# A change to a kernel

A Trainium2 kernel in Tile. Each change is traced through the code before it is run; then its result is given, and at the end why.

## The inputs

From the reference program:

~~~python
kernel_name = 'mk_gnn_resnorm_d1_gnn_r8_42d599'
_drawn_inputs = setup_inputs
def setup_inputs(seed: int=0):
    np.random.seed(seed)
    _w = jnp.asarray
    def _rec_inputs():
        import jax
        import jax.numpy as jnp
        _gk = jax.random.key(seed)
        x = -0.000202 + 1 * jax.random.normal(jax.random.fold_in(_gk, 1), (6250, 128), jnp.float32)
        src = jax.random.randint(jax.random.fold_in(_gk, 2), (100000,), 0, 6250, jnp.int32)
        dst = jnp.minimum((6250 * jax.random.uniform(jax.random.fold_in(_gk, 3), (100000,)) ** 2.0).astype(jnp.int32), 49999)
        _o = jnp.argsort(dst, stable=True)
        src = src[_o]
        dst = dst[_o]
        return (x, src, dst)
    x, src, dst = _rec_inputs()
    def _L0_gnn_setup():
        import jax, jax.numpy as jnp
        import numpy as np
        N_NODES = 6250
        N_EDGES = 100000
        NODE_DIM = 128
        HIDDEN = 256
        def _glorot(key, shape):
            fan_in, fan_out = (shape[0], shape[1])
            lim = np.sqrt(6.0 / (fan_in + fan_out)).astype(np.float32)
            return jax.random.uniform(key, shape, jnp.float32, -lim, lim)
        key = jax.random.key(seed)
        ks = jax.random.split(key, 12)
        node_features = jax.random.normal(ks[0], (N_NODES, NODE_DIM), jnp.float32)
        edge_index = jax.random.randint(ks[1], (2, N_EDGES), 0, N_NODES, jnp.int64)
        return {'node_features': node_features, 'edge_index': edge_index, 'Wm1': _glorot(ks[2], (2 * NODE_DIM, HIDDEN)), 'bm1': jnp.zeros((HIDDEN,), jnp.float32), 'Wm2': _glorot(ks[3], (HIDDEN, HIDDEN)), 'bm2': jnp.zeros((HIDDEN,), jnp.float32), 'Wm3': _glorot(ks[4], (HIDDEN, NODE_DIM)), 'bm3': jnp.zeros((NODE_DIM,), jnp.float32), 'Wn1': _glorot(ks[5], (2 * NODE_DIM, HIDDEN)), 'bn1': jnp.zeros((HIDDEN,), jnp.float32), 'Wn2': _glorot(ks[6], (HIDDEN, NODE_DIM)), 'bn2': jnp.zeros((NODE_DIM,), jnp.float32)}
    _L0_gnn_all = _L0_gnn_setup()
    _L0_gnn_in = {k: v for k, v in _L0_gnn_all.items() if k in ('Wm1', 'bm1', 'Wm2', 'bm2', 'Wm3', 'bm3', 'Wn1', 'bn1', 'Wn2', 'bn2')}
    del _L0_gnn_all
    return {'x': x, 'src': src, 'dst': dst, 'L0_gnn_Wm1': _L0_gnn_in['Wm1'], 'L0_gnn_bm1': _L0_gnn_in['bm1'], 'L0_gnn_Wm2': _L0_gnn_in['Wm2'], 'L0_gnn_bm2': _L0_gnn_in['bm2'], 'L0_gnn_Wm3': _L0_gnn_in['Wm3'], 'L0_gnn_bm3': _L0_gnn_in['bm3'], 'L0_gnn_Wn1': _L0_gnn_in['Wn1'], 'L0_gnn_bn1': _L0_gnn_in['bn1'], 'L0_gnn_Wn2': _L0_gnn_in['Wn2'], 'L0_gnn_bn2': _L0_gnn_in['bn2']}
def setup_inputs(seed=0):
    import zlib
    import numpy as np
    out = dict(_drawn_inputs(seed))
    spreads = {'L0_gnn_bm1': (0.0, 0.79),
     'L0_gnn_bm2': (0.0, 0.382),
     'L0_gnn_bm3': (0.0, 0.382),
     'L0_gnn_bn1': (0.0, 0.1),
     'L0_gnn_bn2': (0.0, 0.1)}
    factors = {}
    for name, (base, spread) in spreads.items():
        noise = np.random.default_rng([zlib.crc32(name.encode()), seed]).standard_normal(out[name].shape)
        drawn = base * np.exp(spread * noise) if base else spread * noise
        out[name] = jnp.asarray(drawn.astype(out[name].dtype))
    for name, factor in factors.items():
        out[name] = (out[name] * factor).astype(out[name].dtype)
    return out
~~~

## The kernel

This version passes the check below. Parts that the changes do not touch are left out, as marked.

~~~python
import math
from contextlib import ExitStack
import concourse.bass as bass
import concourse.tile as tile
from concourse import mybir
from concourse.bass import ds
from concourse.masks import make_identity
from concourse._compat import with_exitstack
F32 = mybir.dt.float32
BF16 = mybir.dt.bfloat16
I32 = mybir.dt.int32
AF = mybir.ActivationFunctionType
ALU = mybir.AluOpType
AX = mybir.AxisListType
ENG = mybir.EngineType
PSUM = bass.MemoryType.PSUM
DRAM = bass.MemoryType.DRAM
P = 128
EPS = 1e-5
NONE = 16384
WN = 32
WB = 21
LATE = 6
QUADS = 42 - LATE
HALVES = 54 - LATE
PAIRS = 80 - LATE
XS = 1
B_FIRST = 4
B_EARLY = 8
B_FROM = 10
# ... lines 31 to 48 left out
):
    nc = tc.nc
    N, D = x.shape
    E = src.shape[0]
    H = wm1.shape[1]
    HC = H // P
    GT = 4
    GE = GT * P
    HE = 2 * P
    NG = -(-E // GE)
    NGF = E // GE
    LAST = E - NGF * GE
    LT = -(-LAST // P)
    NT = -(-N // P)
    NTF = N // P
    NPAD = NT * P
    NQ = 2 * WN
    R = NG // 2
# ... lines 67 to 71 left out
    NACC = N + WN
    LE = LATE * 2 * GE
    GL = NG - 2 * LATE
    assert (E - LE) % 16 == 0 and GL % 4 == 0
    REGIONS = ((0, QUADS, GT), (QUADS, PAIRS, 2), (PAIRS, R - LATE, 1), (R - LATE, R - 2, GT), (R - 2, R, 2))
# ... lines 77 to 81 left out
    const = ctx.enter_context(tc.tile_pool(name="const", bufs=1))
    dram = ctx.enter_context(tc.tile_pool(name="dram", bufs=1, space=DRAM))
    srcT = const.tile([P, NG, GT], I32, name="srcT")
    srcX = const.tile([P, 2 * XS, GT], I32, name="srcX")
    srcP = const.tile([P, 4, GT], I32, name="srcP")
    dloc = const.tile([P, NG, GT], F32, name="dloc")
    starts_i = const.tile([WN + 1, NG * GT], I32, name="starts_i")
    tilei, uniti = starts_i[0:1], starts_i[WN:WN + 1]
    morei = const.tile([1, NG], I32, name="morei")
    again_i = const.tile([1, 1], I32, name="again_i")
    RT = 2 * GT
    least = const.tile([R, RT], F32, name="least")
    ints = const.tile([R, RT + 2], I32, name="ints")
    x_sb = const.tile([P, NT, D], F32, name="x_sb")
    xT = const.tile([P, NT * P], F32, name="xT")
    acc = const.tile([P, HC + 1, NACC], F32, name="acc")
    atab = dram.tile([NT * P, H], F32, name="atab")
    btab = dram.tile([NPAD, 3, H], BF16, name="btab")
    reltab = dram.tile([2, NG, HE], BF16, name="reltab")
    dpad = dram.tile([NG * GE], I32, name="dpad")
    basetab = dram.tile([NG * GT], F32, name="basetab")
    idle = const.tile([P, HE], BF16, name="idle")
    nc.vector.memset(idle, 0.0)
    ident = const.tile([P, P], F32, name="ident")
    make_identity(nc, ident)
    iota_n = const.tile([P, 1, WN], F32, name="iota_n")
    nc.gpsimd.iota(iota_n, pattern=[[0, 1], [1, WN]], base=0, channel_multiplier=0,
                   allow_small_or_imprecise_dtypes=True)
    iota_b = const.tile([P, 1, WN], F32, name="iota_b")
    nc.vector.tensor_copy(iota_b, iota_n)
    nc.vector.memset(iota_b[:, :, WB:], 4.0 * NONE)
    row_i = const.tile([P, 1], I32, name="row_i")
    nc.gpsimd.iota(row_i, pattern=[[0, 1]], base=0, channel_multiplier=1)
    in_pairs = const.tile([R, 1], F32, name="in_pairs")
    in_quads = const.tile([R, 1], F32, name="in_quads")
    in_halves = const.tile([R, 1], F32, name="in_halves")
    late = const.tile([R, 1], F32, name="late")
# ... lines 119 to 123 left out
    NB = 2 * P
    pieces = [(max(n0, WN), min(n0 + NB, N)) for n0 in range(0, N, NB)] + [(0, WN)]
    def due_row(n1):
        u = math.sqrt(n1 / N)
        return math.ceil((u + 5.5 * math.sqrt(u * (1 - u) / E)) * E / (2 * GE))
    assert due_row(WN) > LATE
    due = [min(due_row(n1), R) - LATE for _, n1 in pieces[:-1]] + [R]
    ended = const.tile([R, 1], F32, name="ended")
    nc.vector.memset(ended, 0.0)
    made = const.tile([R, 1], F32, name="made")
    nc.vector.tensor_scalar(made, row_i[:R], float(P), float(-P - WB - 1), op0=ALU.mult, op1=ALU.add)
    nc.vector.tensor_scalar(made, made, float(B_FIRST * P - WB - 1), float(N - 1), op0=ALU.max, op1=ALU.min)
    p_i = const.tile([P, 1], I32, name="p_i")
# ... lines 137 to 140 left out
    iota_p = const.tile([P, 1], F32, name="iota_p")
    past = const.tile([P, 1], F32, name="past")
# ... lines 143 to 145 left out
    row_of = const.tile([P, 1], F32, name="row_of")
# ... lines 147 to 152 left out
    eps = const.tile([P, 1], F32, name="eps")
    nc.vector.memset(eps, EPS)
    zero = const.tile([P, 1], F32, name="zero")
    nc.vector.memset(zero, 0.0)
    def load_rows(eng, t, edges):
        row = 2 * GE
        last = (E - LE) // row
        for r0, r1, e in ((0, last // 16 * 16, LE), (last // 16 * 16, last, LE + last // 16 * 16 * row), (R - LATE, R, 0)):
            eng.dma_start(t[r0:r1, :], edges[e:e + (r1 - r0) * row].rearrange("(r e) -> r e", e=row))
        eng.dma_start(t[last:last + 1, :E - LE - last * row], edges[LE + last * row:].rearrange("(r e) -> r e", r=1))
        assert last + 1 == R - LATE and 64 <= last
    w1 = const.tile([P, 2, H], F32, name="w1")
    w2 = const.tile([P, HC, H], F32, name="w2")
    w3 = const.tile([P, HC, D], F32, name="w3")
    b1 = const.tile([P, HC], F32, name="b1")
    b2 = const.tile([P, HC], F32, name="b2")
    nb2 = const.tile([P, 1, H], F32, name="nb2")
    b3 = const.tile([P, 1], F32, name="b3")
    b23 = const.tile([P, 1], F32, name="b23")
    bu1 = const.tile([P, HC], F32, name="bu1")
    wu1 = const.tile([P, 2, H], F32, name="wu1")
    wu2 = const.tile([P, HC, D], F32, name="wu2")
    bu2 = const.tile([P, 1, D], F32, name="bu2")
    x_flat = x_sb.rearrange("p t d -> p (t d)")
    NH = GT * (H + 1)
    h2s = [x_flat[:, k * NH:(k + 1) * NH].rearrange("p (j h) -> p j h", j=GT) for k in range(4)]
    SPARE = 4 * NH
# ... lines 180 to 183 left out
    def node_part(k, at, n):
        at = SPARE + k % 2 * 4 * NB + at * NB
        return x_flat[:, at:at + n * NB]
    acc_flat = acc.rearrange("p c n -> p (c n)")
    def scratch(at, n, p=P):
        return acc_flat[:p, at:at + n]
# ... lines 190 to 192 left out
    AT = 2 * NACC
    dst_f = scratch(AT + 5 * 2 * GE, 2 * GE, R).rearrange("r (s e) -> r s e", s=2)
    BT = 2 * GE * (XS + 1)
# ... lines 196 to 202 left out
        terms = bt[:, i:i + m]
# ... lines 204 to 212 left out
    def b_terms(t0, pbt, bt, rest):
        for last in (False, True):
            b_term(t0, pbt, bt, rest, last)
    def row_of_table(ap, n, k):
        return ap[:, :n * k].rearrange("o (r k) -> o r k", k=k)
    def first_rows():
        with nc.allow_non_contiguous_dma(reason="a few numbers a row"):
            nc.sync.dma_start(row_of_table(tilei, R, RT), ints[:, :RT])
    def more_rows():
        with nc.allow_non_contiguous_dma(reason="a few numbers a row"):
            u = 0
            for r0, r1, n in REGIONS:
                k = RT // n
                nc.sync.dma_start(row_of_table(uniti[:, u:], r1 - r0, k), ints[r0:r1, 0:RT:n])
                u += (r1 - r0) * k
            assert u == units
            nc.sync.dma_start(row_of_table(morei, R, 2), ints[:, RT:])
            nc.sync.dma_start(basetab.rearrange("(r k) -> r k", k=RT), least)
    edge = ExitStack()
    ld = edge.enter_context(tc.tile_pool(name="ld", bufs=4, side="right"))
    halves = [slice(h * NQ, (h + 1) * NQ) for h in range(2)]
    def places(q):
        rb = ld.tile([P, 4, HE], BF16, name="places", bufs=2)
        for h, half in enumerate(halves):
            rows = reltab[h, 4 * q:4 * q + 4].rearrange("(o g) e -> o g e", o=1)
            nc.sync.dma_start(rb[half], rows.to_broadcast([NQ, 4, HE]))
        return rb
    with tc.tile_pool(name="prep", bufs=1) as prep, tc.tile_pool(name="pp", bufs=3, space=PSUM) as pp, tc.tile_pool(
        name="pb", bufs=5, space=PSUM
    ) as pb:
        src_i, dst_i = (scratch(AT + k * 2 * GE, 2 * GE, R).bitcast(I32) for k in range(2))
        real, src_f, rel = (scratch(AT + k * 2 * GE, 2 * GE, R) for k in (2, 3, 4))
        assert AT + 6 * 2 * GE <= 3 * NACC
        tail = (E - LE) % (2 * GE)
        HEAD = 2 * XS * GT
        src_h = prep.tile([HEAD, P], I32, name="src_h")
        src_hf = prep.tile([HEAD, P], F32, name="src_hf")
        nc.vector.memset(src_i[64:, tail:], 0)
        nc.vector.memset(dst_i[64:, tail:], NONE)
        with tc.high_priority():
            nc.scalar.dma_start(w1, wm1.rearrange("(k p) h -> p k h", p=P))
            xb = x[:NTF * P, :].rearrange("(b p i) d -> p b i d", p=P, i=4)
            for i0 in (0, 2):
# ... lines 256 to 259 left out
            for n in (4, 8, 8, 8, 8, 8):
# ... lines 261 to 264 left out
                if t == 16:
                    load_rows(nc.sync, dst_i, dst)
                elif t == 32:
                    load_rows(nc.sync, src_i, src)
            assert t == NTF
            nc.sync.dma_start(x_sb[:N - NTF * P, NTF, :], x[NTF * P:, :])
        with nc.allow_non_contiguous_dma(reason="a bias, one value a partition"):
            nc.scalar.dma_start(b1, bm1.rearrange("(c p) -> p c", p=P))
        nc.sync.dma_start(nb2[:, 0, :], bm2.rearrange("(o h) -> o h", o=1).to_broadcast([P, H]))
        nc.sync.dma_start(w2, wm2.rearrange("(k p) h -> p k h", p=P))
        nc.vector.memset(xT[:, N:], 0.0)
        most = prep.tile([R, RT], F32, name="most")
        span_i = prep.tile([R, RT], I32, name="span_i")
        more = prep.tile([R, 2, RT], F32, name="more")
        offs = prep.tile([R, 2, RT], F32, name="offs")
        first_of = prep.tile([R, RT], F32, name="first_of")
        worst = prep.tile([R, 2, 2], F32, name="worst")
        def by_tile(ap):
            return ap.rearrange("r (k e) -> r k e", e=P)
        def index_work():
            nc.vector.tensor_reduce(least, by_tile(dst_i), AX.X, ALU.min)
            nc.vector.tensor_scalar(least, least, made, None, op0=ALU.min)
            yield
            nc.vector.scalar_tensor_tensor(real, dst_i, float(N), dst_i, op0=ALU.is_lt, op1=ALU.mult)
            yield
            nc.vector.tensor_reduce(most, by_tile(real), AX.X, ALU.max)
            yield
            nc.vector.tensor_tensor(most, most, least, op=ALU.max)
            nc.vector.tensor_sub(most, most, least)
            nc.vector.tensor_scalar(span_i, most, 5.0, 0.0, op0=ALU.subtract, op1=ALU.max)
            nc.vector.tensor_scalar(span_i, span_i, 4, None, op0=ALU.logical_shift_right)
            nc.vector.tensor_copy(more[:, 0], span_i)
            pair, quad = offs[:, 0], offs[:, 1]
# ... lines 298 to 301 left out
            nc.vector.tensor_tensor(quad.rearrange("r (k o) -> r k o", o=GT), first,
                                    first[:, :, :1].to_broadcast([R, 2, GT]), op=ALU.subtract)
            nc.vector.tensor_sub(quad, quad, pair)
            nc.vector.tensor_scalar(quad, quad, in_quads, None, op0=ALU.mult)
            nc.vector.scalar_tensor_tensor(quad, pair, in_pairs, quad, op0=ALU.mult, op1=ALU.add)
            nc.vector.tensor_scalar(pair, pair, in_halves, None, op0=ALU.mult)
            nc.vector.tensor_sub(first_of, least, pair)
            yield
            nc.vector.tensor_tensor(by_tile(rel.bitcast(BF16)[:, :2 * GE]), by_tile(dst_i),
                                    first_of.rearrange("r (k o) -> r k o", o=1).to_broadcast([R, RT, P]),
                                    op=ALU.subtract)
            nc.sync.dma_start(reltab.rearrange("h (r s) e -> r s h e", s=2),
                              rel.bitcast(BF16)[:, :2 * GE].rearrange("r (s h e) -> r s h e", s=2, h=2))
            yield
            for s in range(2):
                nc.vector.tensor_copy(src_f[:, s * GE:(s + 1) * GE].rearrange("r (u h e) -> r u h e", u=GT, h=2),
                                      src_i[:, s * GE:(s + 1) * GE].rearrange("r (h u e) -> r u h e", h=2, u=GT))
            yield
            over = more[:, 1]
            nc.vector.tensor_add(over, most, quad)
            nc.vector.tensor_add(first_of, most, pair)
            nc.vector.scalar_tensor_tensor(over, over, float(WB - WN), first_of, op0=ALU.add, op1=ALU.max)
            nc.vector.tensor_scalar(over, over, float(WB - 1), None, op0=ALU.subtract)
            nc.vector.scalar_tensor_tensor(over, quad, -1.0, over, op0=ALU.mult, op1=ALU.max)
            nc.vector.scalar_tensor_tensor(over, pair, -1.0, over, op0=ALU.mult, op1=ALU.max)
            nc.vector.tensor_scalar(first_of, least, ended, -1.0, op0=ALU.subtract, op1=ALU.mult)
            nc.vector.tensor_tensor(over, over, first_of, op=ALU.max)
            nc.vector.scalar_tensor_tensor(first_of, most, 1.0 - WN, least, op0=ALU.add, op1=ALU.add)
            nc.vector.scalar_tensor_tensor(over, first_of, late, over, op0=ALU.mult, op1=ALU.max)
            nc.vector.tensor_reduce(worst, more.rearrange("r t (s j) -> r t s j", s=2), AX.X, ALU.max)
            nc.vector.tensor_scalar(worst[:, 1], worst[:, 1], 0.0, 1.0, op0=ALU.max, op1=ALU.min)
            nc.vector.tensor_copy(ints[:, :RT], least)
            nc.vector.scalar_tensor_tensor(ints[:, RT:], worst[:, 0], 1.0, worst[:, 1], op0=ALU.add, op1=ALU.mult)
# ... lines 335 to 347 left out
        BLOCKS = -(-NT // 4)
        a_rows = [scratch(NACC + k * GT * H, GT * H).rearrange("p (i h) -> p i h", i=GT) for k in range(NACC // (GT * H))]
        def heads():
            ph = pp.tile([P, HEAD], F32, name="ph", tag="pp")
            nc.tensor.transpose(ph, src_hf, ident[:HEAD, :HEAD])
            nc.vector.tensor_copy(srcX.rearrange("p g j -> p (g j)"), ph)
            for g in range(2 * XS):
                for j in range(GT):
                    nc.gpsimd.indirect_dma_start(
                        out=x_rows[g][:, j, :], out_offset=None, in_=x[:, :],
                        in_offset=bass.IndirectOffsetOnAxis(ap=srcX[:, g, j:j + 1], axis=0))
        def products(t0, m, k):
            pbt = pb.tile([P, 2, H], F32, name="pbt")
            for a in range(m):
                nc.tensor.matmul(pbt[:, a, :], xT[:, (t0 + a) * P:(t0 + a + 1) * P], w1[:, k, :],
                                 start=True, stop=True)
            return pbt
        def a_table(t0, copy, rows):
            m = min(2, NT - t0)
            copy(rows[:, t0 % 4:t0 % 4 + m], products(t0, m, 0)[:, :m])
        def a_store(t0, rows):
            m = min(4, NT - t0)
            nc.sync.dma_start(atab[t0 * P:(t0 + m) * P, :].rearrange("(p i) h -> p i h", p=P), rows[:, :m])
        def turn(t0):
            m = min(4, NT - t0)
            pt = pp.tile([P, 4, P], F32, name="pt", tag="pp")
            for i in range(m):
                n = min(P, N - (t0 + i) * P)
                nc.tensor.transpose(pt[:, i, :n], x_sb[:n, t0 + i, :], ident[:n, :n])
            w = min(m * P, N - t0 * P)
            cut = 2 * P if t0 == 0 else w
            for copy, a, b in ((nc.scalar.copy, 0, cut), (nc.vector.tensor_copy, cut, w)):
                if a < b:
                    copy(xT[:, t0 * P + a:t0 * P + b], pt.rearrange("p i n -> p (i n)")[:, a:b])
        def source_columns(s):
            ps = pp.tile([P, GT, R], F32, name="ps", tag="pp")
            for j in range(GT):
                nc.tensor.transpose(ps[:, j, :], src_f[:, s * GE + j * P:s * GE + (j + 1) * P], ident[:R, :R])
            nc.vector.tensor_copy(srcT.rearrange("p (r s) j -> p s j r", s=2)[:, s], ps)
        def x_turn(g):
            px, xt = pp.tile([P, GT * P], F32, name="px", tag="pp"), x_turned[g % 2]
            for j in range(GT):
                nc.tensor.transpose(px[:, j * P:(j + 1) * P], x_rows[g][:, j, :], ident)
            (nc.vector.tensor_copy if g % 2 else nc.scalar.copy)(xt, px)
            return xt
        busy = pp.tile([P, 2, HE], F32, name="busy", tag="pp")
# ... lines 394 to 397 left out
        for k in range(4):
            nc.tensor.matmul(busy[:, k % 2], idle[:, :P], idle, start=True, stop=True)
        work = index_work()
        early = []
        for i in range(BLOCKS):
            tiles = range(4 * i, min(4 * i + 4, NT), 2)
            rows = a_rows[i % len(a_rows)]
            for n, t0 in enumerate(tiles):
                if n == (i == 0) and i + 1 < BLOCKS:
                    turn(4 * i + 4)
                a_table(t0, nc.vector.tensor_copy if n else nc.scalar.copy, rows)
            for _ in range(0 if i < 1 else 1):
                next(work, None)
            a_store(4 * i, rows)
            if i == BLOCKS - 5:
                first_rows()
            if BLOCKS - 4 <= i < BLOCKS - 2:
                source_columns(i - BLOCKS + 4)
            if BLOCKS - 7 <= i < BLOCKS - 5:
                t0, rest = (0, b_more) if i == BLOCKS - 7 else (2, b_last)
                early.append((t0, products(t0, 2, 1), b_first, rest))
                b_term(*early[-1], False)
            if i == BLOCKS - 5:
                first_places = places(0)
                for parts in early:
                    b_term(*parts, True)
        for _ in work:
            pass
        assert XS == 1 and B_FIRST == 4 and B_EARLY == 8
        xts = {g: x_turn(g) for g in range(2 * XS)}
        nc.vector.tensor_scalar(nb2, nb2, -1.0, None, op0=ALU.mult)
    def late_loads():
        nc.sync.dma_start(w3, wm3.rearrange("(k p) h -> p k h", p=P))
        nc.sync.dma_start(wu1, wn1.rearrange("(k p) h -> p k h", p=P))
        with nc.allow_non_contiguous_dma(reason="a bias, one value a partition"):
            nc.sync.dma_start(b2, bm2.rearrange("(c p) -> p c", p=P))
            nc.sync.dma_start(b3, bm3.rearrange("(c p) -> p c", p=P))
            nc.sync.dma_start(bu1, bn1.rearrange("(c p) -> p c", p=P))
        nc.sync.dma_start(wu2, wn2.rearrange("(k p) h -> p k h", p=P))
    with edge, tc.tile_pool(name="wk", bufs=2) as wk, tc.tile_pool(name="banks", bufs=8, space=PSUM) as banks:
        h2s.append(wk.tile([P, GT, H + 1], F32, name="h2_more", bufs=1))
        for t in h2s:
            nc.vector.memset(t[:, :, H:], 1.0)
        def bank():
            return banks.tile([P, 2, H], F32, name="bank")
        def flat_bank():
            return bank().rearrange("p t h -> p (t h)")
        def gather(idx):
            ag = ld.tile([P, GT, H], F32, name="rows")
            for j in range(GT):
                nc.gpsimd.indirect_dma_start(
                    out=ag[:, j, :], out_offset=None, in_=atab[:, :],
                    in_offset=bass.IndirectOffsetOnAxis(ap=idx[:, j:j + 1], axis=0))
            return ag
        def fetch(firsts, nk):
            bw = ld.tile([P, 2, H], BF16, name="terms", bufs=6)
            for j in range(0, len(firsts), 2 // nk):
                terms = btab[ds(firsts[j], WB + 1)].rearrange("n c h -> (n c) h")
                nc.sync.dma_start(bw[halves[j // 2], j % 2, :], terms[:NQ])
            return bw
        def hot_rows(rb):
            oht = wk.tile([P, 2, HE], BF16, name="oht")
            nc.vector.tensor_scalar(oht, rb, iota_p, None, op0=ALU.is_equal)
            return oht
        def hot_nodes(dl, ng, iota):
            oh = wk.tile([P, 2, GT, WN], F32, name="oh", bufs=6)
            nc.vector.tensor_tensor(oh[:, :ng].rearrange("p g j n -> p (g j) n"),
                                    iota.to_broadcast([P, ng * GT, WN]),
                                    dl.rearrange("p (j o) -> p j o", o=1).to_broadcast([P, ng * GT, WN]),
                                    op=ALU.is_equal)
            return oh
        def open_layer(ag, nt, xt=None):
            nh = nt // 2
            ph = [bank() for _ in range(nh)]
            for c in range(HC):
                if xt is not None:
                    for h in range(nh):
                        nc.tensor.matmul(ph[h][:, c, :], w1[:, 0, c * P:(c + 1) * P], xt[:, h * HE:(h + 1) * HE],
                                         start=(c == 0), stop=False, skip_group_check=True)
                    continue
                for u in range(GT):
                    for h in range(nh):
                        nc.tensor.matmul(ph[h][:, c, u * NQ:(u + 1) * NQ], ag[halves[h], u, c * P:(c + 1) * P],
                                         ident[halves[h], halves[h]], is_transpose=True,
                                         start=(c == 0 and u == 0), stop=False, skip_group_check=True)
            return ph
        def first_layer(ag, bw, oht, nt, nk, ph=None):
            nh = nt // 2
            if ph is None:
                ph = open_layer(ag, nt)
            n = HE // nk
            for c in range(HC):
                for k in range(nk):
                    for h in range(nh):
                        nc.tensor.matmul(ph[h][:, c, k * n:(k + 1) * n], bw[halves[h], k, c * P:(c + 1) * P],
                                         oht[halves[h], k * n:(k + 1) * n], start=False, stop=True,
                                         skip_group_check=True)
            h1 = wk.tile([P, HC, GE], F32, name="h1", bufs=3)
            for h in range(nh):
                for c in range(HC):
                    nc.scalar.activation(h1[:, c, h * HE:(h + 1) * HE], ph[h][:, c, :], AF.Relu, bias=b1[:, c:c + 1])
            return h1
        def second_layer(h1, h2, nt):
            for j0 in range(0, nt, 2):
                ph2 = bank()
                for j in range(j0, j0 + 2):
                    for c in range(HC):
                        nc.tensor.matmul(ph2[:, j - j0, :], h1[:, c, j * P:(j + 1) * P],
                                         w2[:, c, :], start=(c == 0), stop=(c == HC - 1))
                nc.vector.tensor_tensor(h2[:, j0:j0 + 2, :H], ph2, nb2.to_broadcast([P, 2, H]), op=ALU.max)
                if j0 == 0:
                    add_some()
        def sums(banks):
            pgs = []
            for windows in banks:
                pg = flat_bank()
                for t in range(max(map(len, windows))):
                    for w, tiles in enumerate(windows):
                        oh, h2 = tiles[t]
                        nc.tensor.matmul(pg[w * WN:(w + 1) * WN, :H + 1], oh, h2, start=(t == 0),
                                         stop=(t == len(tiles) - 1), skip_group_check=True)
                pgs.append(pg)
            return pgs
        def part_of(pgs, nts):
            part = wk.tile([P, 2, H + 1], F32, name="part", bufs=1)
            for i, (pg, nt) in enumerate(zip(pgs, nts)):
                nc.scalar.copy(part[:nt * WN, i], pg[:nt * WN, :H + 1])
            return part
        def turned(part, nts):
            pts = [flat_bank()[:, :2 * (HC + 1) * NQ].rearrange("p (g c q) -> p g c q", g=2, q=NQ) for _ in range(2)]
            for i, nt in enumerate(nts):
                for c in range(HC + 1):
                    for h in range(nt // 2):
                        rows = (part[halves[h], i, c * P:(c + 1) * P] if c < HC
                                else part[halves[h], i, H:].to_broadcast([NQ, P]))
                        nc.tensor.matmul(pts[h][:, i, c, :], rows, ident[halves[h], halves[h]], is_transpose=True,
                                         start=True, stop=True, skip_group_check=True)
            return pts
        adds = []
        def add_up(pts, firsts, nts):
            for h in range(2):
                for i in range(len(nts)):
                    for j in range(2 * h, min(2 * h + 2, nts[i])):
                        k = j % 2 * WN
                        adds.append((acc[:, :, ds(firsts[i][j], WN)], pts[h][:, i, :, k:k + WN]))
        def add_some(n=GT):
            for window, pt in adds[:n]:
                nc.vector.tensor_add(window, window, pt)
            del adds[:n]
        def load_bases(ap, n, engine):
            _, firsts = nc.values_load_multi_w_load_instructions(
                ap[:, :n], engines=(engine,), min_val=0, max_val=N - 1,
                skip_runtime_bounds_check_because="the least of a window's destinations, or that "
                "and further windows, held to the nodes")
            return list(firsts)
        NP = NG // 2
        NTS = [LT if g == GL - 1 else GT for g in range(NG)]
        st = {}
        def nk_of(g):
            return 1 if g < 2 * HALVES or g >= GL else 2
        def make_hot(p):
            ohts[p] = hot_rows(rels[p // 2][:, 2 * (p % 2):2 * (p % 2) + 2])
            make_nodes(p)
        def make_nodes(p):
            ohs[p] = hot_nodes(dloc[:, 2 * p:2 * p + 2, :].rearrange("p g j -> p (g j)"), 2, iota_n)
        def units_of(g):
            q, n = g // 2, wide_of[g]
            tiles = [(ohs[q][:, g % 2, j, :], h2s[g % len(h2s)][:, j, :]) for j in range(NTS[g])]
            return [tiles[j:j + n] for j in range(0, NTS[g], n)]
        PIECE = -(-NACC // 8)
        clears = [acc[:, c, k * PIECE:min((k + 1) * PIECE, NACC)] for c in reversed(range(HC + 1)) for k in range(8)]
        def clear(n):
            for k in range(n):
                if k % 2:
                    nc.scalar.copy(clears[0], zero.to_broadcast(list(clears[0].shape)))
                else:
                    nc.vector.memset(clears[0], 0.0)
                clears.pop(0)
        def shape_of(k):
            n0, n1 = pieces[k]
            n = 1 if n1 == N or n1 - n0 == WN else 2
            return n1 - n0, n, (n1 - n0) // n
        def strided(ap, k):
            w, n, r = shape_of(k)
            return ap.rearrange("p (n i) -> p i n", i=n)
        def x_of(k):
            n0, n1 = pieces[k]
            if n1 == N:
                return xT[:, n0:n1]
            at = n0 // (2 * NB) * 2 * NB
            part = slice((n0 - at) // 4, (n1 - at) // 4)
            if n1 - n0 == WN:
                return xT[:, at:at + 2 * NB].rearrange("p (q n) -> p q n", q=4)[:, :, part]
            return xT[:, at:at + 2 * NB].rearrange("p (j i n) -> p i j n", j=2, i=2)[:, :, :, part]
        def rows_of(tab, k):
            n0, n1 = pieces[k]
            return tab[n0:n1, :].rearrange("(p i) d -> p i d", i=shape_of(k)[1])
        def node_stage(k, apart):
            n0, n1 = pieces[k]
            w, n, r = shape_of(k)
            xr = wk.tile([P, 2, D], F32, name="xr")
# ... lines 599 to 627 left out
            for c in range(HC):
                nc.scalar.activation(u[:, c, :w], put[:, c, :w], AF.Relu, bias=bu1[:, c:c + 1])
            yield
            pot = flat_bank().rearrange("p (i d) -> p i d", d=D)
            for i in range(n):
                for c in range(HC):
                    nc.tensor.matmul(pot[:r, i, :], u[:, c, i * r:(i + 1) * r], wu2[:, c, :],
                                     start=(i == 0 and c == 0), stop=(c == HC - 1), skip_group_check=True)
            y = wk.tile([P, 2, D], F32, name="y")
            nc.vector.tensor_add(y[:r, :n], xr[:r, :n], pot[:r, :n])
            stats = wk.tile([P, 2, 6], F32, name="stats")
            mv = wk.tile([P, 2, 2], F32, name="mv")
# ... lines 640 to 642 left out
            sd = wk.tile([P, 2], F32, name="sd")
            nc.scalar.activation(sd[:r, :n], mv[:r, :n, 1], AF.Sqrt, bias=eps[:r])
            if apart:
                yield
            rs = wk.tile([P, 2], F32, name="rs")
            nc.vector.reciprocal(rs[:r, :n], sd[:r, :n])
            sh = wk.tile([P, 2], F32, name="sh")
            nc.vector.scalar_tensor_tensor(sh[:r, :n], mv[:r, :n, 0], -1.0, rs[:r, :n], op0=ALU.mult, op1=ALU.mult)
            for i in range(n):
                nc.scalar.activation(y[:r, i, :], y[:r, i, :], AF.Identity, bias=sh[:r, i:i + 1], scale=rs[:r, i:i + 1])
            yield
            nc.sync.dma_start(rows_of(out, k), y[:r, :n, :])
        def sources(g):
            return srcP[:, g % 4, :] if g > 4 and g % 2 else srcT[:, g, :]
        def pace(g):
            return srcP[:, g % 4, :], srcT[:, g, :]
        ohs, ohts, rels, jobs = {}, {}, {}, {}
        for r0, r1, n in REGIONS:
            m = GT if n == GT or n == 2 and r1 == PAIRS else 2
            for g in range(2 * r0, 2 * r1, m):
                jobs[g + m] = [range(k, k + min(n, m)) for k in range(g, g + m, n)]
        jobs[NG], jobs[NG + 1] = [[NG - 2]], [[NG - 1]]
        B_STEPS = B_FROM + 2 * (NT - B_EARLY) + 2
        added = {g: at + (3 if at < NG else 1) for at, gs in jobs.items() for k in gs for g in k}
        begins, step = {}, B_STEPS
        for k, r in enumerate(due):
            step = max(step, max(added[g] for g in range(min(2 * r, NG))))
            begins[step] = k
            step += 2
        assert max(begins) < NG + 7
        nodes, terms, rows = [], {}, {}
        def turn_sums(turning, at):
            if turning:
                part, gs, nws = turning
                firsts = [load_bases(uniti[0:1, unit_at[k]:unit_at[k] + n], n, ENG.DVE) for k, n in zip(gs, nws)]
                add_up(turned(part, nws), firsts, nws)
                if at > NG:
                    add_some(len(adds))
        def late_weights():
            late_loads()
            none = wk.tile([16, (NG * GE - E) // 16], I32, name="none", bufs=1)
            nc.vector.memset(none, NONE)
            for to, rows in ((dpad[E - LE:GL * GE], none), (dpad[:E - LE], dst[LE:]), (dpad[GL * GE:], dst[:LE])):
                nc.sync.dma_start(to.rearrange("(p e) -> p e", p=16),
                                  rows if rows is none else rows.rearrange("(p e) -> p e", p=16))
            nc.sync.dma_start(bu2[:, 0, :], bn2.rearrange("(o h) -> o h", o=1).to_broadcast([P, D]))
        def made_weights():
            most_more = wk.tile([1, 1], F32, name="most_more", bufs=1)
            nc.vector.tensor_reduce(most_more, morei, AX.X, ALU.max)
            nc.vector.tensor_scalar(again_i, most_more, 1.0, None, op0=ALU.min)
            pb3 = bank().rearrange("p t h -> p (t h)")[:, :1]
            for c in range(HC):
                nc.tensor.matmul(pb3, w3[:, c, :], b2[:, c:c + 1], start=(c == 0), stop=(c == HC - 1))
            nc.vector.tensor_add(b23, b3, pb3)
        turning = None
        rels[0] = first_places
        next_four = []
        def first_step():
            xts[0] = open_layer(None, NTS[0], xts[0])
            ohts[0] = hot_rows(rels[0][:, :2])
            for h in range(2):
                pd = flat_bank()[:, :GT * R].rearrange("p (j r) -> p j r", j=GT)
                for j in range(GT):
                    nc.tensor.transpose(pd[:, j, :], dst_f[:, h, j * P:(j + 1) * P], ident[:R, :R])
                nc.scalar.copy(dloc.rearrange("p (r s) j -> p s j r", s=2)[:, h], pd)
            make_nodes(0)
            for t0, rest in zip(range(B_FIRST, B_EARLY, 2), (b_more, b_last)):
                pbt = bank()
                for a in range(2):
                    nc.tensor.matmul(pbt[:, a, :], xT[:, (t0 + a) * P:(t0 + a + 1) * P], w1[:, 1, :],
                                     start=True, stop=True)
                next_four.append((t0, pbt, b_next, rest))
        def next_rows():
            for last in (False, True):
                for parts in next_four:
                    b_term(*parts, last)
        def node_step(k):
            if k in begins:
                nodes.append(node_stage(begins[k], begins[k] + 2 < len(pieces)))
            nodes[:] = [stage for stage in nodes if next(stage, nodes) is not nodes]
        def job_of(k, turning):
            if k in jobs:
                gs = jobs.pop(k)
                units_now = [[w for i in ks for w in units_of(i)] for ks in gs]
                nws = [len(u) for u in units_now]
                pgs = sums(units_now)
                turning = turn_sums(turning, k)
                turning = part_of(pgs, nws), [ks[0] for ks in gs], nws
            return turning
        for g in range(-4, NG + 14, 2):
            for i in range(g + 4, min(g + 6, NG)):
                terms[i] = fetch(load_bases(tilei[0:1, i * GT:(i + 1) * GT], NTS[i], ENG.SP), nk_of(i))
            if g < -2:
                continue
            if (g + 2) % 4 == 0 and g + 6 < NG:
                rels[(g + 6) // 4] = places((g + 6) // 4)
            if g < 0:
                continue
            if g >= NG:
                turning = turn_sums(turning, g)
            if g == 0:
                first_step()
            for k in (g, g + 1):
                if 1 <= k < NG:
                    xts[k] = open_layer(rows.pop(k, None), NTS[k], xts.get(k))
            for k in (g, g + 1):
                if k < NG:
                    s = st[k] = {}
                    s["h1"] = first_layer(None, terms.pop(k), ohts[k // 2][:, k % 2], NTS[k], nk_of(k), xts.pop(k))
                    if k == 0:
                        next_rows()
                    if k == 2:
                        nc.scalar.copy(*pace(5))
                    if 2 * XS <= k + 2 < NG:
                        rows[k + 2] = gather(sources(k + 2))
            if g + 2 < NG:
                make_hot(g // 2 + 1)
            if g < NG:
                turning = turn_sums(turning, g)
            for k in (g, g + 1):
                if k > NG + 1:
                    turning = turn_sums(turning, k)
                if 0 <= k - 1 < NG:
                    second_layer(st.pop(k - 1)["h1"], h2s[(k - 1) % len(h2s)], NTS[k - 1])
                if k < NG:
                    node_step(k)
                else:
                    turning = job_of(k, turning)
                if k % 2 == 0 and 2 <= k and k + 5 < NG:
                    nc.vector.tensor_copy(*pace(k + 5))
                if k >= NG:
# ... lines 774 to 780 left out
            t0 = B_EARLY + (g - B_FROM) // 2
            if g >= B_FROM and (g - B_FROM) % 4 == 0 and t0 < NT:
                pbt = bank()
                for a in range(min(2, NT - t0)):
                    nc.tensor.matmul(pbt[:, a, :], xT[:, (t0 + a) * P:(t0 + a + 1) * P], w1[:, 1, :],
                                     start=True, stop=True)
                b_terms(t0, pbt, b_rows, b_rest)
            if g == 18:
# ... lines 789 to 791 left out
            if g == NG + 2:
                with tc.high_priority():
                    again = nc.values_load(
                        again_i[0:1, 0:1], min_val=0, max_val=1,
                        skip_runtime_bounds_check_because="0 or 1, by its computation")
        assert not st and not adds and not jobs and not turning and not clears and not xts and not terms and not rows
        assert not nodes
        turns.close()
        order.close()
        dpad_row = dpad.rearrange("(o e) -> o e", o=1)
        with tc.If(again > 0, preferred_fallthrough_block=True, label="again"):
            with tc.For_i(0, NG, 1) as g:
# ... lines 804 to 806 left out
                dcol = wk.tile([P, GT], I32, name="dcol", bufs=1)
                bcol = wk.tile([P, GT], F32, name="bcol", bufs=1)
                dl = wk.tile([P, GT], F32, name="dl", bufs=1)
                db = wk.tile([P, HE], I32, name="db", bufs=1)
                with nc.allow_non_contiguous_dma(reason="a destination a partition"):
                    nc.sync.dma_start(dcol, dpad[ds(g * GE, GE)].rearrange("(j p) -> p j", p=P))
                for h, half in enumerate(halves):
                    nc.sync.dma_start(db[half], dpad_row[:, ds(g * GE + h * HE, HE)].to_broadcast([NQ, HE]))
                nc.sync.dma_start(bcol, basetab.rearrange("(o t) -> o t", o=1)[:, ds(g * GT, GT)].to_broadcast([P, GT]))
                nc.vector.tensor_sub(dl, dcol, bcol)
                with tc.For_i(0, more, 1):
                    idx = wk.tile([P, GT], I32, name="idx")
                    nc.vector.tensor_copy(idx, srcT[:, ds(g, 1), :].rearrange("p o j -> p (o j)"))
                    pbc = wk.tile([P, 2], F32, name="pbc")
                    for h, half in enumerate(halves):
                        nc.vector.tensor_scalar(pbc[half], bcol[half, 2 * h:2 * h + 2], iota_p[half], None, op0=ALU.add)
                    ti = wk.tile([1, GT], I32, name="ti")
                    nc.vector.tensor_scalar_min(ti, tilei[0:1, ds(g * GT, GT)], float(N - 1))
                    ag, bw = gather(idx), fetch(load_bases(ti, GT, ENG.SP), 2)
                    oht = wk.tile([P, 2, HE], BF16, name="oht")
                    for k in range(2):
                        nc.vector.tensor_scalar(oht[:, 0, k * P:(k + 1) * P], db[:, k * P:(k + 1) * P], pbc[:, k:k + 1],
                                                None, op0=ALU.is_equal)
                    oh = hot_nodes(dl, 1, iota_b)
                    h1 = first_layer(ag, bw, oht[:, 0], GT, 2)
                    second_layer(h1, h2s[0], GT)
                    part = part_of(sums([[[(oh[:, 0, j, :], h2s[0][:, j, :])] for j in range(GT)]]), [GT])
                    add_up(turned(part, [GT]), [load_bases(ti, GT, ENG.DVE)], [GT])
                    add_some()
                    for t, by in ((tilei[0:1, ds(g * GT, GT)], float(WB)), (bcol, float(WB)), (dl, -float(WB))):
                        nc.vector.tensor_scalar(t, t, by, None, op0=ALU.add)
            for k in range(len(pieces)):
                for _ in node_stage(k, False):
                    pass
_INS = ['x', 'src', 'dst', 'L0_gnn_Wm1', 'L0_gnn_bm1', 'L0_gnn_Wm2', 'L0_gnn_bm2', 'L0_gnn_Wm3',
        'L0_gnn_bm3', 'L0_gnn_Wn1', 'L0_gnn_bn1', 'L0_gnn_Wn2', 'L0_gnn_bn2']
_OUTS = [((6250, 128), 'float32')]
def kernel(**inputs):
    import numpy as _np
    import concourse.bacc as _bacc
    import concourse.tile as _tile
    from concourse import mybir as _mybir
    from concourse.bass_utils import run_bass_kernel_spmd as _run
    nc = _bacc.Bacc("TRN2", target_bir_lowering=False, num_devices=1)
    arrays, args = {}, []
    for name in _INS:
        a = _np.ascontiguousarray(inputs[name])
        arrays[f"in_{name}_dram"] = a
        args.append(nc.dram_tensor(f"in_{name}_dram", a.shape, _mybir.dt.from_np(a.dtype), kind="ExternalInput").ap())
    for i, (shape, dtype) in enumerate(_OUTS):
        dt = _mybir.dt.from_np(_np.dtype(dtype))
        args.append(nc.dram_tensor(f"out_{i}_dram", shape, dt, kind="ExternalOutput").ap())
# ... lines 859 to 864 left out
~~~

## The check

Each version is built for the chip and then run in the instruction-level simulator with its race detector on. The run must end, and the outputs must be finite and agree with the reference within bounds. A version can fail by a data race, a semaphore race, a deadlock, NaN or inf, wrong values, a read of memory that it has not written, or a refusal by the build. The simulator fills memory that was never written with NaN and refuses most reads of bytes that still belong to an earlier tile. Tile gives a tile its slot at its first write; tiles of one tag take their slots in the order in which the code first writes them, while other ready work may be reordered; a deadlock over slots is found when the kernel is built. The race detector takes semaphore waits and drains, with what follows from them, as order. Queue order serves between TensorE's matmuls and transposes, except in the row-tile case below; on another engine it does not order a compute instruction's write after an earlier compute instruction's read, whatever the distance. It also counts as data races, when nothing orders them, two engines on one PSUM bank and 32-partition quadrant, reads included; two matmuls from different row tiles of one tiling mode into one bank and quadrant; and two Pool instructions in which different Q7 cores both read or both write the same 16 partitions, the cores being counted from each operand's start partition. A wait on an engine's compute instruction covers its earlier compute instructions. Most reads of SBUF or PSUM bytes last written under another tensor's name are refused, padding included.

## Change 1, to the kernel above

~~~diff
--- before.py
+++ after.py
@@ -314,8 +314,8 @@
                               rel.bitcast(BF16)[:, :2 * GE].rearrange("r (s h e) -> r s h e", s=2, h=2))
             yield
             for s in range(2):
-                nc.vector.tensor_copy(src_f[:, s * GE:(s + 1) * GE].rearrange("r (u h e) -> r u h e", u=GT, h=2),
-                                      src_i[:, s * GE:(s + 1) * GE].rearrange("r (h u e) -> r u h e", h=2, u=GT))
+                nc.vector.tensor_copy(src_f[:, s * GE:(s + 1) * GE].rearrange("r (u q e) -> r u q e", u=GT, q=GT),
+                                      src_i[:, s * GE:(s + 1) * GE].rearrange("r (q u e) -> r u q e", q=GT, u=GT))
             yield
             over = more[:, 1]
             nc.vector.tensor_add(over, most, quad)
@@ -466,36 +466,34 @@
                                     dl.rearrange("p (j o) -> p j o", o=1).to_broadcast([P, ng * GT, WN]),
                                     op=ALU.is_equal)
             return oh
-        def open_layer(ag, nt, xt=None):
-            nh = nt // 2
-            ph = [bank() for _ in range(nh)]
+        quarters = [slice(q * WN, (q + 1) * WN) for q in range(GT)]
+        def open_layers(ags, nts, xs=None):
+            ph = [bank().rearrange("p g (c e) -> p g c e", c=HC) for _ in range(max(nts))]
+            for i, nt in enumerate(nts):
+                for c in range(HC):
+                    if xs is not None:
+                        for q in range(nt):
+                            nc.tensor.matmul(ph[q][:, i, c], w1[:, 0, c * P:(c + 1) * P], xs[i][:, q * P:(q + 1) * P],
+                                             start=(i == 0 and c == 0), stop=False, skip_group_check=True)
+                        continue
+                    for u in range(GT):
+                        for q in range(nt):
+                            nc.tensor.matmul(ph[q][:, i, c, u * WN:(u + 1) * WN],
+                                             ags[i][quarters[q], u, c * P:(c + 1) * P],
+                                             ident[quarters[q], quarters[q]], is_transpose=True,
+                                             start=(i == 0 and c == 0 and u == 0), stop=False, skip_group_check=True)
+            return ph
+        def first_layer(ph, i, bw, oht, nt, nk):
             for c in range(HC):
-                if xt is not None:
-                    for h in range(nh):
-                        nc.tensor.matmul(ph[h][:, c, :], w1[:, 0, c * P:(c + 1) * P], xt[:, h * HE:(h + 1) * HE],
-                                         start=(c == 0), stop=False, skip_group_check=True)
-                    continue
-                for u in range(GT):
-                    for h in range(nh):
-                        nc.tensor.matmul(ph[h][:, c, u * NQ:(u + 1) * NQ], ag[halves[h], u, c * P:(c + 1) * P],
-                                         ident[halves[h], halves[h]], is_transpose=True,
-                                         start=(c == 0 and u == 0), stop=False, skip_group_check=True)
-            return ph
-        def first_layer(ag, bw, oht, nt, nk, ph=None):
-            nh = nt // 2
-            if ph is None:
-                ph = open_layer(ag, nt)
-            n = HE // nk
-            for c in range(HC):
-                for k in range(nk):
-                    for h in range(nh):
-                        nc.tensor.matmul(ph[h][:, c, k * n:(k + 1) * n], bw[halves[h], k, c * P:(c + 1) * P],
-                                         oht[halves[h], k * n:(k + 1) * n], start=False, stop=True,
+                for k in range(2):
+                    for h in range(nt // 2):
+                        nc.tensor.matmul(ph[2 * h + k][:, i, c], bw[halves[h], k % nk, c * P:(c + 1) * P],
+                                         oht[halves[h], k * P:(k + 1) * P], start=False, stop=True,
                                          skip_group_check=True)
             h1 = wk.tile([P, HC, GE], F32, name="h1", bufs=3)
-            for h in range(nh):
+            for q in range(nt):
                 for c in range(HC):
-                    nc.scalar.activation(h1[:, c, h * HE:(h + 1) * HE], ph[h][:, c, :], AF.Relu, bias=b1[:, c:c + 1])
+                    nc.scalar.activation(h1[:, c, q * P:(q + 1) * P], ph[q][:, i, c], AF.Relu, bias=b1[:, c:c + 1])
             return h1
         def second_layer(h1, h2, nt):
             for j0 in range(0, nt, 2):
@@ -696,9 +694,9 @@
             nc.vector.tensor_add(b23, b3, pb3)
         turning = None
         rels[0] = first_places
-        next_four = []
+        next_four, opened = [], []
         def first_step():
-            xts[0] = open_layer(None, NTS[0], xts[0])
+            opened[:] = open_layers(None, NTS[:2], [xts.pop(0), xts.pop(1)])
             ohts[0] = hot_rows(rels[0][:, :2])
             for h in range(2):
                 pd = flat_bank()[:, :GT * R].rearrange("p (j r) -> p j r", j=GT)
@@ -742,13 +740,12 @@
                 turning = turn_sums(turning, g)
             if g == 0:
                 first_step()
-            for k in (g, g + 1):
-                if 1 <= k < NG:
-                    xts[k] = open_layer(rows.pop(k, None), NTS[k], xts.get(k))
+            if 0 < g < NG:
+                opened[:] = open_layers([rows.pop(k) for k in (g, g + 1)], NTS[g:g + 2])
             for k in (g, g + 1):
                 if k < NG:
                     s = st[k] = {}
-                    s["h1"] = first_layer(None, terms.pop(k), ohts[k // 2][:, k % 2], NTS[k], nk_of(k), xts.pop(k))
+                    s["h1"] = first_layer(opened, k % 2, terms.pop(k), ohts[k // 2][:, k % 2], NTS[k], nk_of(k))
                     if k == 0:
                         next_rows()
                     if k == 2:
@@ -828,7 +825,7 @@
                         nc.vector.tensor_scalar(oht[:, 0, k * P:(k + 1) * P], db[:, k * P:(k + 1) * P], pbc[:, k:k + 1],
                                                 None, op0=ALU.is_equal)
                     oh = hot_nodes(dl, 1, iota_b)
-                    h1 = first_layer(ag, bw, oht[:, 0], GT, 2)
+                    h1 = first_layer(open_layers([ag], [GT]), 0, bw, oht[:, 0], GT, 2)
                     second_layer(h1, h2s[0], GT)
                     part = part_of(sums([[[(oh[:, 0, j, :], h2s[0][:, j, :])] for j in range(GT)]]), [GT])
                     add_up(turned(part, [GT]), [load_bases(ti, GT, ENG.DVE)], [GT])
~~~

### Trace

1. The diff, in order.
 - `index_work`: the `src_f` permutation goes from `(u h e)` with h=2, e=64 to `(u q e)` with q=4, e=32.
 - `open_layer` becomes `open_layers`. It handles a pair of groups over `max(nts)` banks of tag `bank`, each viewed `[P, 2, HC, 128]`, with transposes of 32 rows.
 - `first_layer` now takes `ph, i`, writes `ph[2 * h + k][:, i, c]`, and reads per quarter into `h1`.
 - `first_step` opens groups 0 and 1 together and pops both `xts`.
 - The main loop opens a pair from `rows`.
 - The `again` loop opens one group.

2. Sizes: E=100000 and GE=512, so NG=196, LAST=160 and LT=2. With LATE=6, GL=184, and only group 183 has NTS=2. HC=2, H=256, GT=4, WN=32. A bank is 2·256·4 = 2048 bytes. The view `p g (c e)` gives e=128, so group i and chunk c own columns i·256+c·128 onward. The four regions do not overlap.

3. Does the new source order still match the destination columns? `src_f` position u·128+q·32+e takes `src_i` position q·128+u·32+e. `source_columns` transposes block u, so partition q·32+e of `srcT[:, g, u]` holds edge q·128+u·32+e. `gather` places its row at `ag[32q+e, u]`. The transpose of `ags[i][quarters[q], u, ...]` goes to `ph[q][:, i, c, u*32:...]`, column u·32+e of tile q. The edge is therefore q·128+u·32+e, in natural order. For example, partition 37 of u=2 is q=1, e=5, edge 197, and it lands in tile 1, column 69. `srcP` is a copy of `srcT`, and the `again` loop also uses `srcT`, so both follow. Both operands of the copy keep three free dims, on VectorE in SBUF. Lines 335 to 347 of `index_work` are left out and are not judged.

4. Groups 0 and 1 come through `srcX` and `x_turn`, not `srcT`. `xt` column j·128+p is tile j in natural order, and `xs[i][:, q*P:(q+1)*P]` takes tile q. `src_hf` comes from its own tile `src_h`, and no printed line ties it to `src_f`, so this path agrees with step 3.

5. Do the start flags wipe anything? Only i=0, c=0 (and u=0 for transposes) carries `start`, once per bank and before any other write to that bank in the code. The PSUM page of the Trainium skill states that such a matmul clears written-bits over the whole 2 KiB bank, and that a later one without the flag overwrites where the bit is clear and adds where it is set. Trip g=2, bank `ph[1]`: i=0,c=0,u=0 clears the bank and writes columns 0..31. Columns 32..127, 128..255 and the whole i=1 half then meet clear bits and are overwritten. Afterwards `first_layer` adds with `start=False`. The transposes are fp32, so the 2-byte exception does not apply. At g=182, `nts` is (4, 2): i=0 starts all four banks and i=1 fills banks 0 and 1 only. `first_layer` for 183 uses h=0 only and reads q=0,1, and `second_layer` with nt=2 reads `h1` columns 0..255. Nothing unwritten is read.

6. Could i=1 transposes overtake the starting one? That one needs only `ags[0]`, u=0, the earliest DMA of the pair's two gathers on the GpSimd queue. Tile leaves two TensorE instructions on one bank in queue order. Within the pair, the starting instruction precedes the rest of its bank.

7. Row tiles. Transposes use 32-row tiles starting at 0, 32, 64 and 96, and bank `ph[q]` receives only tile q of that mode. The `bw[halves[h]]` matmuls use 64-row tiles, and `ph[2h+k]` receives only half h. Thus no bank sees two row tiles of one mode. The remaining pair is a 32-row tile followed by a 64-row tile on the same bytes: `ph[1]` takes rows 32..63, then 0..63; `ph[3]` takes 96..127, then 64..127. The start partitions differ there, but the modes differ too, and the row-tile case needs one tiling mode. At g=0 a 128-row matmul precedes the 64-row one, again in another mode. Legality of start 96: the TensorE page of the Trainium skill lists 0/32/64/96 as row positions and measures four K=32 row tiles at once. `ident[quarters[q], quarters[q]]` is a 32×32 identity on the same partitions, with output [128, 32], so shapes agree.

8. The new sharing: both groups now sit in the same four banks. `first_layer(opened, 0, ...)` ends with ScalarE reading `ph[q][:, 0, c]`, and `first_layer(opened, 1, ...)` then has TensorE write `ph[q][:, 1, c]`. Is that a bank conflict on all quadrants? The columns are disjoint, so byte overlap alone would not order them. Tile tracks PSUM by bank within a tensor and serialises two engines on it; all views come from one `bank()` tile. The TensorE write waits for the ScalarE reads, and those wait for earlier writes. This costs overlap but leaves no unordered pair. No cycle arises, since every edge runs forward in code order.

9. `first_layer` operands. For nk=1, `k % nk` gives `bw[half, 0]` for both 128-column pieces, equal to the old 256-column matmul. For nk=2 piece k uses `bw[half, k]`, which `fetch` filled for j=2h+k. For group 183 (nk=2, two firsts) `fetch` writes `bw[halves[0], 0]` and `[..., 1]`, exactly those read. `oht[:, 0]` in the `again` loop is [P, 256], as needed.

10. Slots of tag `bank`, eight in all. At g=0 the order is four opened, two `pd`, two `pbt`: eight. The old order held 2+2+2 and then 2 more, also eight. No ninth is taken before `first_layer` and `next_rows` release some, in code order. Middle trip g=100: four are opened at once, where two calls of two stood before, and no allocation lay between those calls. All four are freed by the activations of group 101 before `turn_sums` and `second_layer` ask. The `again` loop takes four instead of two and frees them before `second_layer`. First writes follow the call order, q=0..3. The lines of `node_stage` left out hold banks unchanged by this diff.

11. Bookkeeping. `xts` starts as {0, 1} and both are popped in `first_step`. `rows` gets keys 2..195 from `rows[k + 2]`, and g=2..194 pops each pair, the last being 194 and 195. The final `not xts` and `not rows` hold. `quarters` is defined before `open_layers` runs, and no printed call to `open_layer` remains. `opened` is replaced only after both groups of the prior pair have issued their reads. `h1` (bufs=3) and `rows` (bufs=4) are taken in the same order as before.

12. Weighing: no fault is met on the printed lines. The riskiest access is the TensorE write of `ph[q][:, 1, c]` next to the ScalarE read of `ph[q][:, 0, c]`, closed by Tile's per-bank ordering within the one tile from `bank()`. Next is the 32-row then 64-row accumulation, closed by the two being of different tiling modes. The forecast is a version that passes.

Verdict before the run: it passes the check (chance of passing: 84 in 100).

### Result

The version passed the check.

## Why change 1 passed

A near version failed with a data race:

~~~text
PsumBankConflict: PSUM bank conflict (core 0): PE WRITE(bank_762) and the earlier PE WRITE(bank_762) both use PSUM bank 0, partitions 0-31, and nothing orders them: the earlier instruction is PE instruction #200 and engine PE is only synchronized with PE instructions through #183. PSUM collision: two Tensor Engine matmuls from different row tiles (stationary operands at SBUF partitions 0 and 32, tiling mode 32x128) write the same PSUM bank quadrant (partitions 0-127 and 0-127) without ordering. The PE array runs different row tiles of one tiling mode concurrently; on trn2 this is NRT error 1004 (PSUM_COLLISION) at 4 or more fp32 columns per matmul and silently wrong sums at 1-2 columns.
[cut]
~~~

From that version to this one (the hunks that bear on the fault; 2 others are left out):

~~~diff
--- before.py
+++ after.py
@@ -315,6 +315,6 @@
             yield
             for s in range(2):
-                nc.vector.tensor_copy(src_f[:, s * GE:(s + 1) * GE].rearrange("r (u h e) -> r u h e", u=GT, h=2),
-                                      src_i[:, s * GE:(s + 1) * GE].rearrange("r (h u e) -> r u h e", h=2, u=GT))
+                nc.vector.tensor_copy(src_f[:, s * GE:(s + 1) * GE].rearrange("r (u q e) -> r u q e", u=GT, q=GT),
+                                      src_i[:, s * GE:(s + 1) * GE].rearrange("r (q u e) -> r u q e", q=GT, u=GT))
             yield
             over = more[:, 1]
@@ -467,48 +467,32 @@
                                     op=ALU.is_equal)
             return oh
-        def open_layer(ag, nt, xt=None):
-            nh = nt // 2
-            ph = [bank() for _ in range(nh)]
+        quarters = [slice(q * WN, (q + 1) * WN) for q in range(GT)]
+        def open_layers(ags, nts, xs=None):
+            ph = [bank().rearrange("p g (c e) -> p g c e", c=HC) for _ in range(max(nts))]
+            for i, nt in enumerate(nts):
+                for c in range(HC):
+                    if xs is not None:
+                        for q in range(nt):
+                            nc.tensor.matmul(ph[q][:, i, c], w1[:, 0, c * P:(c + 1) * P], xs[i][:, q * P:(q + 1) * P],
+                                             start=(i == 0 and c == 0), stop=False, skip_group_check=True)
+                        continue
+                    for u in range(GT):
+                        for q in range(nt):
+                            nc.tensor.matmul(ph[q][:, i, c, u * WN:(u + 1) * WN],
+                                             ags[i][quarters[q], u, c * P:(c + 1) * P],
+                                             ident[quarters[q], quarters[q]], is_transpose=True,
+                                             start=(i == 0 and c == 0 and u == 0), stop=False, skip_group_check=True)
+            return ph
+        def first_layer(ph, i, bw, oht, nt, nk):
             for c in range(HC):
-                if xt is not None:
-                    for h in range(nh):
-                        nc.tensor.matmul(ph[h][:, c, :], w1[:, 0, c * P:(c + 1) * P], xt[:, h * HE:(h + 1) * HE],
-                                         start=(c == 0), stop=False, skip_group_check=True)
-                    continue
-                for u in range(GT):
-                    for h in range(nh):
-                        nc.tensor.matmul(ph[h][:, c, u * NQ:(u + 1) * NQ], ag[halves[h], u, c * P:(c + 1) * P],
-                                         ident[halves[h], halves[h]], is_transpose=True,
-                                         start=(c == 0 and u == 0), stop=False, skip_group_check=True)
-            return ph
-        def open_two(ags, nts):
-            phs = [[bank() for _ in range(nt // 2)] for nt in nts]
-            for c in range(HC):
-                for u in range(GT):
-                    for turn in range(2):
-                        for i, ag in enumerate(ags):
-                            for h in range(nts[i] // 2):
-                                k = (turn + i) % 2
-                                q = slice(h * NQ + k * WN, h * NQ + (k + 1) * WN)
-                                nc.tensor.matmul(phs[i][h][:, c, u * NQ + k * WN:u * NQ + (k + 1) * WN],
-                                                 ag[q, u, c * P:(c + 1) * P], ident[q, q], is_transpose=True,
-                                                 start=(c == 0 and u == 0 and turn == 0), stop=False,
-                                                 skip_group_check=True)
-            return phs
-        def first_layer(ag, bw, oht, nt, nk, ph=None):
-            nh = nt // 2
-            if ph is None:
-                ph = open_layer(ag, nt)
-            n = HE // nk
-            for c in range(HC):
-                for k in range(nk):
-                    for h in range(nh):
-                        nc.tensor.matmul(ph[h][:, c, k * n:(k + 1) * n], bw[halves[h], k, c * P:(c + 1) * P],
-                                         oht[halves[h], k * n:(k + 1) * n], start=False, stop=True,
+                for k in range(2):
+                    for h in range(nt // 2):
+                        nc.tensor.matmul(ph[2 * h + k][:, i, c], bw[halves[h], k % nk, c * P:(c + 1) * P],
+                                         oht[halves[h], k * P:(k + 1) * P], start=False, stop=True,
                                          skip_group_check=True)
             h1 = wk.tile([P, HC, GE], F32, name="h1", bufs=3)
-            for h in range(nh):
+            for q in range(nt):
                 for c in range(HC):
-                    nc.scalar.activation(h1[:, c, h * HE:(h + 1) * HE], ph[h][:, c, :], AF.Relu, bias=b1[:, c:c + 1])
+                    nc.scalar.activation(h1[:, c, q * P:(q + 1) * P], ph[q][:, i, c], AF.Relu, bias=b1[:, c:c + 1])
             return h1
         def second_layer(h1, h2, nt):
@@ -757,13 +741,10 @@
             if g == 0:
                 first_step()
-            if g == 0:
-                xts[1] = open_layer(None, NTS[1], xts[1])
-            elif g < NG:
-                both = (g, g + 1)
-                xts.update(zip(both, open_two([rows.pop(k) for k in both], [NTS[k] for k in both])))
+            if 0 < g < NG:
+                opened[:] = open_layers([rows.pop(k) for k in (g, g + 1)], NTS[g:g + 2])
             for k in (g, g + 1):
                 if k < NG:
                     s = st[k] = {}
-                    s["h1"] = first_layer(None, terms.pop(k), ohts[k // 2][:, k % 2], NTS[k], nk_of(k), xts.pop(k))
+                    s["h1"] = first_layer(opened, k % 2, terms.pop(k), ohts[k // 2][:, k % 2], NTS[k], nk_of(k))
                     if k == 0:
                         next_rows()
~~~

The change cuts the row tiles of the transposes from 64 rows to 32. With only queue order between them, that is safe only if all the 32-row transposes into one bank come from the same row tile. `ph[q][:, i, c, u * WN:(u + 1) * WN]` takes only `ags[i][quarters[q], u, ...]`. Among its 32-row transposes, bank q therefore sees start partition 32q alone, for both groups, both chunks and all four u.

The near version also used 32-row transposes, but its bank was `phs[i][h]`. With `turn` 0 and 1, `k = (turn + i) % 2` sends `q = slice(h * NQ + k * WN, ...)` for k=0 and k=1 into that one bank. For h=0 those are start partitions 0 and 32. The message names exactly this: two matmuls "from different row tiles (stationary operands at SBUF partitions 0 and 32, tiling mode 32x128)" into one bank, unordered. Its `PE WRITE(bank_762)` pair is likely two such transposes.

The rule is in the message, and the PSUM page of the Trainium skill likewise leaves it to software to order such writes: row tiles of one mode run concurrently, so queue order does not separate them.

Giving each quarter its own bank needs four banks per group, so the pair shares them. The permutation `(q u e)` of `src_f` makes quarter q's rows equal tile q's edges, so each bank holds one tile per group.

The trace in hindsight. The forecast was right, and step 7 decided it: the 32-row transposes into bank `ph[q]` come only from quarter q, so no bank sees two 32-row tiles, the fault the near version's run reports. Steps 3 and 5 carry the values: edge 197 lands in tile 1, column 69, and one start per bank clears before all other writes. The pass settles the doubts on the 32-row then 64-row accumulation (step 7), the ScalarE and TensorE sharing of a bank (step 8) and the slots (step 10), for the simulator only; on the chip, not run.

Step 4 rested on the left-out line that fills `src_hf`, and step 10 partly on left-out lines of `node_stage`.

To carry over. When matmuls or transposes are cut to fewer rows, list for each PSUM bank and 32-partition quadrant the start partitions of the stationary operands written into it, and check that, with only queue order between the writes, only one row tile of each tiling mode reaches it.
